# A change to a kernel

A Trainium2 kernel in Tile for eight cores. Each change is traced through the code before it is run; then its result is given, and at the end why.

## The inputs

From the reference program:

~~~python
kernel_name = 'mk_decoder_preln_d1_seqx_r8_06d996'
~~~

The reference program's inputs, by name, type and shape, before any split over the cores:

~~~text
x: bfloat16 [4, 256, 256]
ctx_1024: bfloat16 [4, 256, 128]
L0_attn_Wq: bfloat16 [256, 256]
L0_attn_Wk: bfloat16 [256, 256]
L0_attn_Wv: bfloat16 [256, 256]
L0_attn_Wo: bfloat16 [256, 256]
L0_xattn_Wq: bfloat16 [128, 128]
L0_xattn_bq: bfloat16 [128]
L0_xattn_Wk: bfloat16 [128, 128]
L0_xattn_bk: bfloat16 [128]
L0_ffn_router_w: bfloat16 [256, 64]
L0_ffn_router_bias: bfloat16 [64]
L0_ffn_wg: bfloat16 [64, 256, 64]
L0_ffn_wu: bfloat16 [64, 256, 64]
L0_ffn_wd: bfloat16 [64, 64, 256]
L0_ffn_swg: bfloat16 [2, 256, 256]
L0_ffn_swu: bfloat16 [2, 256, 256]
L0_ffn_swd: bfloat16 [2, 256, 256]
~~~

## The kernel

This version passes the check below.

~~~python
from concourse import mybir, bass
from concourse.libnrt import PhysicalAddress, get_dma_mask_from_physical
from concourse.replica_groups import logical_to_physical_core_id
BF = mybir.dt.bfloat16
F32 = mybir.dt.float32
F16 = mybir.dt.float16
FR = mybir.dt.float32r
ALU = mybir.AluOpType
ACT = mybir.ActivationFunctionType
AX = mybir.AxisListType
NEG = -1e30
def input_shard_spec():
    return {
        "x": (("core_a", "core_b"), None, None),
        "ctx_1024": (("core_a", "core_b"), None, None),
    }
def kernel(tc, ins, outs):
    nc = tc.nc
    from contextlib import ExitStack
    with ExitStack() as es:
        cst = es.enter_context(tc.tile_pool(name="cst", bufs=1))
        wk = es.enter_context(tc.tile_pool(name="wk", bufs=1))
        psS = es.enter_context(tc.tile_pool(name="psS", bufs=3, space=bass.MemoryType.PSUM))
        psM = es.enter_context(tc.tile_pool(name="psM", bufs=2, space=bass.MemoryType.PSUM))
        def T(shape, dt, name, pool=cst):
            return pool.tile(shape, dt, name=name)
        x_d = ins["x"][0]
        ctx_d = ins["ctx_1024"][0]
        SET = mybir.EngineType
        def ld(out, in_):
            nc.sync.dma_start(out=out, in_=in_)
        x_sb = T([128, 2, 256], BF, "x_sb")
        ld(x_sb[:], x_d.rearrange("(s p) d -> p s d", p=128))
        w3 = {}
        for n in ("Wq", "Wk", "Wv"):
            w3[n] = T([128, 2, 256], BF, n)
        ctx_sb = T([128, 2, 128], BF, "ctx_sb")
        xw = T([128, 2, 128], BF, "xw")
        xb = T([128, 2], BF, "xb")
        wo_sb = T([128, 2, 256], BF, "wo_sb")
        ld(w3["Wq"][:], ins["L0_attn_Wq"].rearrange("(p t) f -> p t f", t=2))
        ld(wo_sb[:], ins["L0_attn_Wo"].rearrange("(p t) f -> p t f", t=2))
        ld(w3["Wk"][:], ins["L0_attn_Wk"].rearrange("(p t) f -> p t f", t=2))
        ld(ctx_sb[:], ctx_d.rearrange("(s p) c -> p s c", p=128))
        ld(xw[:, 0, :], ins["L0_xattn_Wq"][:, :])
        ld(xw[:, 1, :], ins["L0_xattn_Wk"][:, :])
        ld(w3["Wv"][:], ins["L0_attn_Wv"].rearrange("(p t) f -> p t f", t=2))
        ld(xb[:, 0:1], ins["L0_xattn_bq"].rearrange("(p o) -> p o", o=1))
        ld(xb[:, 1:2], ins["L0_xattn_bk"].rearrange("(p o) -> p o", o=1))
        wst = {"g": T([128, 32, 256], BF, "wst_g"), "u": T([128, 32, 256], BF, "wst_u")}
        w_ex = {"g": T([128, 4, 2048], BF, "w_g"), "u": T([128, 4, 2048], BF, "w_u")}
        def load_ex(piece, nm):
            for h in range(2):
                nc.sync.dma_start(
                    out=wst[nm][64 * h : 64 * h + 64, piece * 8 : piece * 8 + 8],
                    in_=ins["L0_ffn_w" + nm][32 * h + piece * 8 : 32 * h + piece * 8 + 8].rearrange(
                        "e (p t) f -> p e (t f)", t=4
                    ),
                )
        def relayout(piece, nm):
            nc.gpsimd.tensor_copy(
                w_ex[nm][:, :, piece * 512 : piece * 512 + 512].rearrange("p t (e f) -> p t e f", f=64),
                wst[nm][:, piece * 8 : piece * 8 + 8].rearrange("p e (t f) -> p t e f", t=4),
            )
        load_ex(0, "g")
        pid_s = nc.sync.partition_id()
        par_s = pid_s % 2
        xq_sb = T([128, 1, 256], BF, "xq_sb")
        ld(xq_sb[:], x_d.rearrange("(i q) d -> i q d", q=2)[:, bass.ds(par_s, 1), :])
        load_ex(1, "g")
        load_ex(0, "u")
        load_ex(1, "u")
        rw_sb = T([128, 2, 64], BF, "rw_sb")
        nc.sync.dma_start(out=rw_sb[:], in_=ins["L0_ffn_router_w"].rearrange("(p t) f -> p t f", t=2))
        rb_sb = T([128, 64], BF, "rb_sb")
        nc.sync.dma_start(
            out=rb_sb[:],
            in_=ins["L0_ffn_router_bias"].rearrange("(o e) -> o e", o=1).to_broadcast([128, 64]),
        )
        for piece, nm in ((2, "g"), (3, "g"), (2, "u"), (3, "u")):
            load_ex(piece, nm)
        w_sh = {"g": T([128, 4, 256], BF, "sh_g"), "u": T([128, 4, 256], BF, "sh_u")}
        for nm in ("g", "u"):
            for h in range(2):
                nc.sync.dma_start(
                    out=w_sh[nm][64 * h : 64 * h + 64], in_=ins["L0_ffn_sw" + nm][h].rearrange("(p t) c -> p t c", t=4)
                )
        wd_sb = T([128, 4, 8, 256], BF, "wd_sb")
        for eg in (0, 2, 1, 3):
            nc.sync.dma_start(
                out=wd_sb[:, eg],
                in_=ins["L0_ffn_wd"].rearrange("e f d -> (e f) d").rearrange("(g p c) d -> g p c d", g=4, c=8)[eg],
            )
        sd_sb = T([128, 2, 2, 256], BF, "sd_sb")
        nc.sync.dma_start(out=sd_sb[:], in_=ins["L0_ffn_swd"].rearrange("s (c p) d -> p s c d", p=128))
        with tc.manual_schedule(engines={SET.PE, SET.Activation, SET.DVE, SET.Pool}):
            eps = T([128, 1], F32, "eps")
            nc.vector.memset(eps[:], 1e-5)
            junk = T([128, 128], BF, "junk")
            nc.vector.memset(junk[:], 0.5)
            ident = T([128, 128], BF, "ident")
            nc.gpsimd.memset(ident[:], 0.0)
            nc.gpsimd.affine_select(
                out=ident[:], in_=ident[:], compare_op=ALU.not_equal, fill=1.0, base=0, pattern=[[-1, 128]], channel_multiplier=1
            )
            cm = T([128, 128], BF, "cm")
            nc.gpsimd.memset(cm[:], 0.0)
            nc.gpsimd.affine_select(
                out=cm[:], in_=cm[:], compare_op=ALU.is_ge, fill=NEG, base=0, pattern=[[1, 128]], channel_multiplier=-1
            )
            wqp = T([128, 2, 16, 32], BF, "wqp")
            wkp = T([128, 2, 16, 32], BF, "wkp")
            nc.gpsimd.memset(wqp[:], 0.0)
            nc.gpsimd.memset(wkp[:], 0.0)
            kb4 = T([128, 4], F32, "kb4")
            nc.gpsimd.memset(kb4[:], 0.0)
            nc.gpsimd.affine_select(
                out=kb4[:], in_=kb4[:], compare_op=ALU.not_equal, fill=-1.0, base=-16, pattern=[[-32, 4]], channel_multiplier=1
            )
            nc.gpsimd.tensor_copy(wqp[:, :, :, 0:16], w3["Wq"][:].rearrange("p t (h d) -> p t h d", d=16))
            nc.gpsimd.tensor_copy(wkp[:, :, :, 0:16], w3["Wk"][:].rearrange("p t (h d) -> p t h d", d=16))
            PT = T([128, 4, 2, 512], F16, "PT")
            nc.gpsimd.memset(PT[:, :, :, 256:512], 0.0)
            identf = T([128, 128], F32, "identf")
            nc.gpsimd.tensor_copy(identf[:], ident[:])
            for piece, nm in ((0, "g"), (1, "g"), (0, "u"), (1, "u"), (2, "g"), (3, "g"), (2, "u"), (3, "u")):
                relayout(piece, nm)
            mA = T([128, 128], BF, "mA")
            nc.vector.memset(mA[:, 64:128], 0.0)
            mB = T([128, 128], BF, "mB")
            nc.vector.memset(mB[:, 0:64], NEG)
            mexp = T([128, 2, 4, 32], F16, "mexp")
            nc.vector.memset(mexp[:], 0.0)
            mexp1 = [T([128, 2, 2, 32], F16, "mexp1%d" % j) for j in range(2)]
            for j in range(2):
                nc.vector.memset(mexp1[j][:], 0.0)
            va = T([128, 2, 16, 17], F16, "va")
            nc.vector.memset(va[:, :, :, 16:17], 1.0)
            par_v = nc.vector.partition_id() % 2
            identh = T([128, 128], F16, "identh")
            nc.vector.tensor_copy(identh[:], ident[:])
            dmy = T([128, 1], F32, "dmy")
            nc.scalar.activation(dmy[:], eps[:], ACT.Sqrt)
            par_a = nc.scalar.partition_id() % 2
            def warm(ps, n):
                for _ in range(n):
                    nc.tensor.matmul(
                        ps, lhsT=junk[:], rhs=junk[:].unsqueeze(1).to_broadcast([128, 4, 128]), start=True, stop=True,
                        skip_group_check=True,
                    )
            def rstd(xin, n, nm, mid=None):
                st = T([128, n, 6], F32, "st" + nm)
                mv = T([128, n, 2], F32, "mv" + nm)
                for s in range(n):
                    nc.vector.bn_stats(out=st[:, s], in_=xin(s))
                for s in range(n):
                    nc.vector.bn_aggr(out=mv[:, s], in_=st[:, s])
                if mid:
                    mid()
                sd = T([128, n], F32, "sd" + nm)
                nc.scalar.activation(sd[:], mv[:, :, 1], ACT.Sqrt, bias=eps[:])
                rs = T([128, n], F32, "rs" + nm)
                nc.vector.reciprocal(rs[:], sd[:])
                return mv, rs
            def prefill_max(sp):
                for ii in range(2):
                    for gg in range(2):
                        for s, m in ((0, mA), (1, mB)):
                            nc.tensor.matmul(
                                sp[:, ii, gg, s], lhsT=m[:], rhs=ident[:], start=(gg == 0 and s == 0), stop=False,
                                skip_group_check=True,
                            )
            cmq = T([128, 64], BF, "cmq")
            def masks():
                nc.vector.tensor_copy(cmq[:].unsqueeze(2), cm[:].rearrange("k (i q) -> k i q", q=2)[:, :, bass.ds(par_v, 1)])
                nc.vector.tensor_copy(mA[:, 0:64], cmq[:])
                nc.vector.tensor_copy(mB[:, 64:128], cmq[:])
            mv1, rs1 = rstd(lambda s: x_sb[:, s], 2, "1", masks)
            xn = T([128, 2, 256], F16, "xn")
            for s in range(2):
                nc.vector.tensor_scalar(
                    out=xn[:, s], in0=x_sb[:, s], scalar1=mv1[:, s, 0:1], scalar2=rs1[:, s : s + 1],
                    op0=ALU.subtract, op1=ALU.mult,
                )
            nc.scalar.activation(dmy[:], rs1[:, 0:1], ACT.Exp)
            ebk = psS.tile([128, 2, 512], F32, name="S")
            warm(ebk[:, 0], 7)
            wtp = psS.tile([128, 4, 128], BF, name="S")
            for r in range(2):
                for t in range(2):
                    nc.tensor.transpose(
                        wtp[:, 2 * r + t], wo_sb[:, r].rearrange("r (p t) -> r t p", t=2)[:, t], ident[:]
                    )
            woT = T([128, 4, 128], FR, "woT")
            nc.vector.tensor_copy(woT[:], wtp[:])
            kb = T([128, 1], F32, "kb")
            nc.vector.reduce_sum(kb[:], kb4[:], axis=AX.X)
            pts = []
            xnT = T([128, 2, 256], F16, "xnT")
            xnTq = T([128, 2, 128], F16, "xnTq")
            for t in range(2):
                pt = psM.tile([128, 256], F16, name="m")
                pts.append(pt)
                for s in range(2):
                    nc.tensor.transpose(
                        pt[:, s * 128 : (s + 1) * 128], xn[:, s].rearrange("n (p t) -> n t p", t=2)[:, t], identh[:]
                    )
            for t, cp_, par in ((0, nc.scalar.copy, par_a), (1, nc.vector.tensor_copy, par_v)):
                cp_(xnTq[:, t].unsqueeze(2), pts[t][:].rearrange("p (i q) -> p i q", q=2)[:, :, bass.ds(par, 1)])
                cp_(xnT[:, t], pts[t][:])
            cps = psS.tile([128, 4, 128], BF, name="S")
            for s in range(2):
                nc.tensor.transpose(cps[:, s], ctx_sb[:, s], ident[:])
                nc.tensor.transpose(cps[:, 2 + s], xw[:, s], ident[:])
            cT = T([128, 4, 128], BF, "cT")
            nc.scalar.copy(cT[:], cps[:])
            s00 = psS.tile([128, 2, 2, 2, 128], F32, name="S")
            prefill_max(s00)
            kps = [psM.tile([128, 2, 256], F32, name="m") for _ in range(2)]
            kTs = [T([128, 256], F16, "kT%d" % k) for k in range(4)]
            qT = T([128, 4, 128], F16, "qT")
            def qk(r):
                qps = ebk[:, 1, 256 * r : 256 * r + 256].rearrange("p (g n) -> p g n", g=2)
                for gg in range(2):
                    for t in range(2):
                        nc.tensor.matmul(
                            qps[:, gg], lhsT=wqp[:, t, 8 * r + 4 * gg : 8 * r + 4 * gg + 4].rearrange("p h d -> p (h d)"),
                            rhs=xnTq[:, t], start=(t == 0), stop=(t == 1),
                        )
                for gg in range(2):
                    for t in range(2):
                        nc.tensor.matmul(
                            kps[gg][:, r], lhsT=wkp[:, t, 8 * r + 4 * gg : 8 * r + 4 * gg + 4].rearrange("p h d -> p (h d)"),
                            rhs=xnT[:, t], start=(t == 0), stop=(t == 1), skip_group_check=True,
                        )
                nc.scalar.mul(qT[:, 2 * r : 2 * r + 2], qps, 0.0625)
                if r == 0:
                    nc.vector.tensor_scalar_add(kTs[0][:], kps[0][:, 0], kb[:])
                else:
                    nc.scalar.activation(kTs[2][:], kps[0][:, 1], ACT.Identity, bias=kb[:])
                nc.scalar.activation(kTs[2 * r + 1][:], kps[1][:, r], ACT.Identity, bias=kb[:])
            def max_scores(sp, r, j):
                for gg in range(2):
                    for s in range(2):
                        for ii in range(2):
                            i = 2 * j + ii
                            nc.tensor.matmul(
                                sp[:, ii, gg, s], lhsT=qT[32 * i : 32 * i + 16, 2 * r + gg],
                                rhs=kTs[2 * r + gg][32 * i : 32 * i + 16, s * 128 : (s + 1) * 128],
                                start=False, stop=True, skip_group_check=True,
                            )
            def max_reduce(sp, r, j):
                nc.vector.tensor_reduce(
                    out=(mexp1[j][:, :, :, 16] if r else mexp[:, :, 2 * j : 2 * j + 2, 16]).rearrange("p g i -> p i g"),
                    in_=sp[:].rearrange("p i g s k -> p i g (s k)"), op=ALU.max, axis=AX.X,
                )
            qk(0)
            s01 = psS.tile([128, 2, 2, 2, 128], F32, name="S")
            prefill_max(s01)
            max_scores(s00, 0, 0)
            max_reduce(s00, 0, 0)
            qk(1)
            xbf = T([128, 2], F32, "xbf")
            nc.scalar.copy(xbf[:], xb[:])
            max_scores(s01, 0, 1)
            max_reduce(s01, 0, 1)
            vps = ebk[:, 0].rearrange("p (s d) -> p s d", s=2)
            for s in range(2):
                for t in range(2):
                    nc.tensor.matmul(
                        vps[:, s], lhsT=xnT[:, t, s * 128 : (s + 1) * 128], rhs=w3["Wv"][:, t], start=(t == 0), stop=(t == 1)
                    )
            pq = psM.tile([128, 2, 256], F32, name="m")
            for s in range(2):
                nc.tensor.matmul(pq[:, s], lhsT=cT[:, 2 + s], rhs=cT[:, 0:2].rearrange("p s n -> p (s n)"), start=True, stop=True)
            xqk = T([128, 2, 256], F32, "xqk")
            for s in range(2):
                nc.scalar.activation(xqk[:, s], pq[:, s], ACT.Identity, bias=xbf[:, s : s + 1])
            qTa = T([128, 4, 128], F16, "qTa")
            def max_transpose(src, p0, p1):
                mT = psM.tile([128, 2, 128], F16, name="m")
                for gg in range(2):
                    nc.tensor.transpose(mT[p0:p1, gg], src[:, gg].rearrange("p i c -> p (i c)"), identh[:])
                return mT
            def add_max(mT, r, p0, p1):
                nc.vector.tensor_add(
                    qTa[p0:p1, 2 * r : 2 * r + 2], mT[p0:p1], qT[p0:p1, 2 * r : 2 * r + 2]
                )
            def probs(r, j, nwarm=0):
                sp = psS.tile([128, 2, 512], F32, name="S")
                warm(sp[:, 0], nwarm)
                for ii in range(2):
                    nc.tensor.matmul(
                        sp[:, ii, 0:256].rearrange("p (g q) -> p g q", q=128)[:, :, 0:64], lhsT=ident[:],
                        rhs=cmq[:].unsqueeze(1).to_broadcast([128, 2, 64]), start=True, stop=False, skip_group_check=True,
                    )
                    nc.tensor.matmul(
                        sp[:, ii, 256:384].rearrange("p (g q) -> p g q", q=64), lhsT=ident[:],
                        rhs=cmq[:].unsqueeze(1).to_broadcast([128, 2, 64]), start=False, stop=False, skip_group_check=True,
                    )
                for gg in range(2):
                    for s, off, q0 in ((0, gg * 128, 0), (1, 256 + gg * 64, 64)):
                        for ii in range(2):
                            i = 2 * j + ii
                            nc.tensor.matmul(
                                sp[:, ii, off : off + 128 - q0], lhsT=kTs[2 * r + gg][32 * i : 32 * i + 17, s * 128 : (s + 1) * 128],
                                rhs=qTa[32 * i : 32 * i + 17, 2 * r + gg, q0:128], start=False, stop=True, skip_group_check=True,
                            )
                nc.scalar.activation(PT[:, 2 * r + j, :, 0:256], sp[:, :, 0:256], ACT.Exp, scale=4.0)
                nc.scalar.activation(
                    PT[:, 2 * r + j, :, 256:512].rearrange("p i (g z q) -> p i g z q", g=2, z=2)[:, :, :, 1],
                    sp[:, :, 256:384].rearrange("p i (g q) -> p i g q", g=2), ACT.Exp, scale=4.0,
                )
            nc.scalar.copy(va[:, :, :, 0:16], vps.rearrange("p s (h d) -> p s h d", d=16))
            s10 = psS.tile([128, 2, 2, 2, 128], F32, name="S")
            prefill_max(s10)
            max_scores(s10, 1, 0)
            ep = psM.tile([128, 2, 256], F32, name="m")
            for s in range(2):
                nc.tensor.matmul(ep[:, s], lhsT=xqk[:, 0, s * 128 : (s + 1) * 128], rhs=xqk[:, 1], start=True, stop=True)
            xm = T([128, 2], F32, "xm")
            ee = T([128, 2, 256], F32, "ee")
            xs = T([128, 2], F32, "xs")
            xr = T([128, 2], F32, "xr")
            an = T([128, 2, 256], F32, "an")
            def energy_exp(s):
                nc.scalar.activation(ee[:, s], ep[:, s], ACT.Exp, bias=xm[:, s : s + 1], accum_out=xs[:, s : s + 1])
            s11 = psS.tile([128, 2, 2, 2, 128], F32, name="S")
            prefill_max(s11)
            max_reduce(s10, 1, 0)
            nc.vector.tensor_reduce(out=xm[:], in_=ep[:], op=ALU.max, axis=AX.X, negate=True)
            for s in range(2):
                energy_exp(s)
            add_max(max_transpose(mexp, 0, 128), 0, 0, 128)
            max_scores(s11, 1, 1)
            probs(0, 0)
            max_reduce(s11, 1, 1)
            probs(0, 1)
            m10 = max_transpose(mexp1[0], 0, 64)
            nc.vector.reciprocal(xr[:], xs[:])
            def attention(s):
                nc.vector.tensor_scalar(
                    out=an[:, s], in0=ee[:, s], scalar1=xr[:, s : s + 1], scalar2=-1.0 / 256, op0=ALU.mult, op1=ALU.add
                )
            attention(0)
            add_max(m10, 1, 0, 64)
            probs(1, 0)
            add_max(max_transpose(mexp1[1], 64, 128), 1, 64, 128)
            attention(1)
            probs(1, 1)
            rwr = T([128, 2, 64], FR, "rwr")
            nc.vector.tensor_copy(rwr[:], rw_sb[:])
            atp = psM.tile([128, 2, 256], F32, name="m")
            for s in range(2):
                v = an[:, s].rearrange("m (p t) -> m t p", t=2)
                for t in range(2):
                    nc.tensor.transpose(atp[:, t, s * 128 : (s + 1) * 128], v[:, t], identf[:])
            aT = T([128, 2, 256], FR, "aT")
            nc.vector.tensor_copy(aT[:], atp[:])
            xqp = psM.tile([128, 2, 128], BF, name="m")
            for t in range(2):
                nc.tensor.transpose(xqp[:, t], xq_sb[:, 0].rearrange("r (p t) -> r t p", t=2)[:, t], ident[:])
            xqT = T([128, 2, 128], FR, "xqT")
            nc.vector.tensor_copy(xqT[:], xqp[:])
            nc.scalar.activation(dmy[:], PT[:, 3, 1, 511:512], ACT.Sqrt)
            opw = psS.tile([128, 512], F32, name="S")
            ops = opw[:, 0:272].rearrange("p (h d) -> p h d", d=17)
            def pv(part, h):
                g, i = h // 4, h % 4
                blk = PT[:, (g // 2) * 2 + i // 2, i % 2]
                if part == 0:
                    nc.tensor.matmul(
                        ops[:, h], lhsT=blk[:, (g % 2) * 128 : (g % 2) * 128 + 128], rhs=va[:, 0, h],
                        start=(h == 0), stop=False, skip_group_check=True,
                    )
                else:
                    nc.tensor.matmul(
                        ops[:, h], lhsT=blk[:, 256 + (g % 2) * 128 : 384 + (g % 2) * 128], rhs=va[:, 1, h],
                        start=False, stop=True, skip_group_check=True,
                    )
            for h in range(8):
                pv(0, h)
            for h in range(8, 16):
                pv(0, h)
            for h in range(16):
                pv(1, h)
            agx = psS.tile([128, 256], F32, name="S")
            agc = psS.tile([128, 256], F32, name="S")
            nc.tensor.matmul(agx[:], lhsT=ident[:], rhs=xq_sb[:, 0], start=True, stop=False)
            w2p = psM.tile([128, 2, 256], F32, name="m")
            for r in range(2):
                for t in range(2):
                    nc.tensor.matmul(w2p[:, r], lhsT=woT[:, 2 * r + t], rhs=aT[:, t], start=(t == 0), stop=(t == 1))
            w2 = T([128, 2, 256], FR, "w2")
            nc.scalar.copy(w2[:], w2p[:])
            rinv = T([128, 16], F32, "rinv")
            nc.vector.reciprocal(rinv[:], ops[:, :, 16])
            on = T([128, 16, 16], F16, "on")
            nc.vector.tensor_mul(on[:], ops[:, :, 0:16], rinv[:].unsqueeze(2).to_broadcast([128, 16, 16]))
            otp = psM.tile([128, 2, 128], F16, name="m")
            ov = on[:].rearrange("q h d -> q (h d)").rearrange("q (p t) -> q t p", t=2)
            for t in range(2):
                nc.tensor.transpose(otp[:, t], ov[:, t], identh[:])
            oT = T([128, 2, 128], F16, "oT")
            nc.vector.tensor_copy(oT[:], otp[:])
            oTr = T([128, 2, 128], FR, "oTr")
            nc.scalar.copy(oTr[:], otp[:])
            for t in range(2):
                nc.tensor.matmul(agx[:], lhsT=oT[:, t], rhs=wo_sb[:, t], start=False, stop=(t == 1))
            for t in range(2):
                nc.tensor.matmul(agc[:], lhsT=xqT[:, t], rhs=aT[:, t], start=(t == 0), stop=False)
            for t in range(2):
                nc.tensor.matmul(agc[:], lhsT=oTr[:, t], rhs=w2[:, t], start=False, stop=(t == 1))
            warm(opw[:], 11)
            _, rs2 = rstd(lambda s: agx[:], 1, "2")
            x1 = T([128, 256], F32, "x1")
            nc.scalar.copy(x1[:], agx[:])
            x2 = T([128, 1, 256], F32, "x2")
            nc.vector.scalar_tensor_tensor(
                out=x2[:, 0], in0=agc[:], scalar=rs2[:], in1=x1[:], op0=ALU.mult, op1=ALU.add
            )
            mv3, rs3 = rstd(lambda s: x2[:, s], 1, "3")
            xb3 = T([128, 256], BF, "xb3")
            xn3 = T([128, 256], F32, "xn3")
            for o in (xb3, xn3):
                nc.vector.tensor_scalar(
                    out=o[:], in0=x2[:, 0], scalar1=mv3[:, 0, 0:1], scalar2=rs3[:], op0=ALU.subtract, op1=ALU.mult
                )
            nc.scalar.activation(dmy[:], rs3[:], ACT.Exp)
            x3p = psM.tile([128, 4, 128], BF, name="m")
            for t in range(4):
                for h in range(2):
                    nc.tensor.transpose(
                        x3p[64 * h : 64 * h + 64, t], xb3[:].rearrange("n (p t) -> n t p", t=4)[:, t], ident[:]
                    )
            x3T = T([128, 4, 128], BF, "x3T")
            nc.vector.tensor_copy(x3T[:], x3p[:])
            x3q = psM.tile([128, 2, 128], F32, name="m")
            for t in range(2):
                nc.tensor.transpose(x3q[:, t], xn3[:].rearrange("n (p t) -> n t p", t=2)[:, t], identf[:])
            x3r = T([128, 2, 128], FR, "x3r")
            nc.scalar.copy(x3r[:], x3q[:])
            lps = psM.tile([128, 64], F32, name="m")
            def logits():
                for t in range(2):
                    nc.tensor.matmul(lps[:], lhsT=x3r[:, t], rhs=rwr[:, t], start=(t == 0), stop=(t == 1))
            def proj(sp, c0, nm, grp, cg, hook=None):
                for c in range(4):
                    if hook and c == 1:
                        hook()
                    for t in range(4):
                        for h in range(2):
                            w = w_ex[nm][64 * h : 64 * h + 64, t, grp * 1024 : grp * 1024 + 1024]
                            nc.tensor.matmul(
                                sp[:, h, c0 + c], lhsT=w.rearrange("p (m c) -> p m c", c=8)[:, :, 4 * cg + c],
                                rhs=x3T[64 * h : 64 * h + 64, t], start=(t == 0), stop=(t == 3),
                            )
            units = [(0, 0), (0, 1), (1, 0), (1, 1)]
            gps, ups, sgs, h2s = {}, {}, {}, {}
            def gate(u, hook=None):
                gps[u] = psS.tile([128, 2, 4, 128], F32, name="S")
                proj(gps[u], 0, "g", *units[u], hook)
                sgs[u] = wk.tile([128, 2, 4, 128], BF, name="sg", bufs=4)
                nc.scalar.activation(sgs[u][:], gps[u][:], ACT.Silu)
            def upm(u, hook=None):
                ups[u] = psS.tile([128, 2, 4, 128], F32, name="S")
                proj(ups[u], 0, "u", *units[u], hook)
            gps[0] = psS.tile([128, 2, 4, 128], F32, name="S")
            proj(gps[0], 0, "g", *units[0], logits)
            lmx = T([128, 1], F32, "lmx")
            nc.vector.tensor_reduce(out=lmx[:], in_=lps[:], op=ALU.max, axis=AX.X, negate=True)
            ex = T([128, 64], F32, "ex")
            nc.scalar.activation(ex[:], lps[:], ACT.Exp, bias=lmx[:])
            nc.scalar.activation(dmy[:], ex[:, 0:1], ACT.Silu)
            lb = T([128, 64], F32, "lb")
            nc.vector.tensor_add(lb[:], lps[:], rb_sb[:])
            top = T([128, 8], F32, "top")
            nc.vector.max(out=top[:], in_=lb[:])
            em = T([128, 64], F32, "em")
            es_ = T([128, 1], F32, "es_")
            nc.vector.scalar_tensor_tensor(out=em[:], in0=lb[:], scalar=top[:, 3:4], in1=ex[:], op0=ALU.is_ge, op1=ALU.mult, accum_out=es_[:])
            er = T([128, 1], F32, "er")
            nc.vector.reciprocal(er[:], es_[:])
            c8 = T([128, 64, 8], BF, "c8")
            nc.vector.tensor_scalar_mul(c8[:], em[:].unsqueeze(2).to_broadcast([128, 64, 8]), er[:])
            sp = psS.tile([128, 2, 2, 2, 128], F32, name="S")
            def shared(k, nm):
                for c in range(2):
                    for t in range(4):
                        for h in range(2):
                            nc.tensor.matmul(
                                sp[:, h, k, c], lhsT=w_sh[nm][64 * h : 64 * h + 64, t, c * 128 : (c + 1) * 128],
                                rhs=x3T[64 * h : 64 * h + 64, t], start=(t == 0), stop=(t == 3),
                            )
            shared(0, "g")
            shared(1, "u")
            cp = psM.tile([128, 4, 128], BF, name="m")
            def cps_():
                for eg in range(4):
                    nc.tensor.transpose(cp[:, eg], c8[:, eg * 16 : (eg + 1) * 16].rearrange("n e r -> n (e r)"), ident[:])
            upm(0, cps_)
            ss = T([128, 2, 2, 128], BF, "ss")
            nc.scalar.activation(ss[:], sp[:, :, 0], ACT.Silu)
            sgs[0] = wk.tile([128, 2, 4, 128], BF, name="sg", bufs=4)
            nc.scalar.activation(sgs[0][:], gps[0][:], ACT.Silu)
            hs = T([128, 2, 2, 128], BF, "hs")
            nc.vector.tensor_mul(hs[:], ss[:], sp[:, :, 1])
            ce = T([128, 4, 128], BF, "ce")
            nc.vector.tensor_copy(ce[:], cp[:])
            def hidden(u):
                grp = units[u][0]
                sgc = wk.tile([128, 2, 4, 128], BF, name="sgc", bufs=2)
                nc.vector.tensor_mul(
                    sgc[:], sgs[u][:],
                    ce[:].rearrange("p (h g) n -> p h g n", g=2)[:, :, grp].unsqueeze(2).to_broadcast([128, 2, 4, 128]),
                )
                h2s[u] = wk.tile([128, 2, 4, 128], BF, name="h2", bufs=4)
                nc.vector.tensor_mul(h2s[u][:], sgc[:], ups[u][:])
            def down(u, y_ps, d):
                grp, cg = units[u]
                for h in range(2):
                    for c in range(4):
                        nc.tensor.matmul(
                            y_ps[:], lhsT=h2s[u][:, h, c], rhs=wd_sb[:, 2 * h + grp, 4 * cg + c, d],
                            start=(u == 0 and h == 0 and c == 0), stop=False,
                        )
            for u in range(1, 4):
                hidden(u - 1)
                gate(u)
                upm(u)
            hidden(3)
            ys = []
            for part in range(2):
                d = slice(part * 128, part * 128 + 128)
                y_ps = psM.tile([128, 128], F32, name="m")
                for u in range(4):
                    down(u, y_ps, d)
                for h in range(2):
                    for c in range(2):
                        nc.tensor.matmul(
                            y_ps[:], lhsT=hs[:, h, c], rhs=sd_sb[:, h, c, d], start=False, stop=(h == 1 and c == 1)
                        )
                ys.append(T([128, 128], BF, f"y{part}"))
                nc.vector.tensor_add(ys[part][:], y_ps[:], x2[:, 0, d])
        groups = [(0, 1), (1, 1), (2, 2)]
        every = [T([128, 2 * n, 256], BF, f"every{k}") for k, (_, n) in enumerate(groups)]
        with tc.collective(replica_groups=[list(range(8))], shared_outs=[e[:] for e in every], sems=3) as cc:
            for arm in tc.SwitchCoreId([mybir.EngineType.Pool], n=128):
                rank = arm.logical % 8
                to = PhysicalAddress.from_phys(logical_to_physical_core_id(arm.logical - rank, 0))
                masks = [
                    get_dma_mask_from_physical(logical_to_physical_core_id(arm.logical - rank + r, 0), to.phys)
                    for r in range(8)
                ]
                k = min(rank // 2, 2)
                for part in range(2):
                    cc.remote_dma(
                        every[k][:, rank - 2 * groups[k][0], part * 128 : part * 128 + 128], ys[part][:],
                        remote_sem=cc.sems[k], pid=to.pnc, routing_id=to.rid, dma_engine_mask=masks[rank],
                    )
                if rank == 0:
                    for k, (b, n) in enumerate(groups):
                        total = 2 * sum(m.bit_count() for m in masks[2 * b : 2 * b + 2 * n])
                        cc.wait_inc(cc.sems[k], total, acquire=[every[k][:]])
        with tc.If(pid_s == 0):
            for k, (b, n) in enumerate(groups):
                nc.sync.dma_start(
                    out=outs[0][b : b + n].rearrange("b (i q) d -> i b (q d)", q=2),
                    in_=every[k][:].rearrange("i (b q) d -> i b (q d)", q=2),
                )
~~~

## The check

Each version is built for the chip and then run in the instruction-level simulator with its race detector on. The run must end, and the outputs must be finite and agree with the reference within bounds. A version can fail by a data race, a semaphore race, a deadlock, NaN or inf, wrong values, a read of memory that it has not written, or a refusal by the build. The simulator fills memory that was never written with NaN and refuses most reads of bytes that still belong to an earlier tile. Tile gives a tile its slot at its first write; tiles of one tag take their slots in the order in which the code first writes them, while other ready work may be reordered; a deadlock over slots is found when the kernel is built.

## Change 1, to the kernel above

~~~diff
--- before.py
+++ after.py
@@ -427,15 +427,16 @@
                     out=o[:], in0=x2[:, 0], scalar1=mv3[:, 0, 0:1], scalar2=rs3[:], op0=ALU.subtract, op1=ALU.mult
                 )
             nc.scalar.activation(dmy[:], rs3[:], ACT.Exp)
-            x3p = psM.tile([128, 4, 128], BF, name="m")
+            x3p = [psM.tile([128, 2, 128], BF, name="m") for _ in range(2)]
+            x3T = [T([128, 2, 128], BF, f"x3T{k}") for k in range(2)]
             for t in range(4):
                 for h in range(2):
                     nc.tensor.transpose(
-                        x3p[64 * h : 64 * h + 64, t], xb3[:].rearrange("n (p t) -> n t p", t=4)[:, t], ident[:]
-                    )
-            x3T = T([128, 4, 128], BF, "x3T")
-            nc.vector.tensor_copy(x3T[:], x3p[:])
-            x3q = psM.tile([128, 2, 128], F32, name="m")
+                        x3p[t // 2][64 * h : 64 * h + 64, t % 2], xb3[:].rearrange("n (p t) -> n t p", t=4)[:, t], ident[:]
+                    )
+            nc.vector.tensor_copy(x3T[0][:], x3p[0][:])
+            nc.scalar.copy(x3T[1][:], x3p[1][:])
+            x3q = psS.tile([128, 2, 128], F32, name="S")
             for t in range(2):
                 nc.tensor.transpose(x3q[:, t], xn3[:].rearrange("n (p t) -> n t p", t=2)[:, t], identf[:])
             x3r = T([128, 2, 128], FR, "x3r")
@@ -444,16 +445,16 @@
             def logits():
                 for t in range(2):
                     nc.tensor.matmul(lps[:], lhsT=x3r[:, t], rhs=rwr[:, t], start=(t == 0), stop=(t == 1))
-            def proj(sp, c0, nm, grp, cg, hook=None):
+            def proj(sp, c0, nm, grp, cg, hook=None, at=1):
                 for c in range(4):
-                    if hook and c == 1:
+                    if hook and c == at:
                         hook()
                     for t in range(4):
                         for h in range(2):
                             w = w_ex[nm][64 * h : 64 * h + 64, t, grp * 1024 : grp * 1024 + 1024]
                             nc.tensor.matmul(
                                 sp[:, h, c0 + c], lhsT=w.rearrange("p (m c) -> p m c", c=8)[:, :, 4 * cg + c],
-                                rhs=x3T[64 * h : 64 * h + 64, t], start=(t == 0), stop=(t == 3),
+                                rhs=x3T[t // 2][64 * h : 64 * h + 64, t % 2], start=(t == 0), stop=(t == 3),
                             )
             units = [(0, 0), (0, 1), (1, 0), (1, 1)]
             gps, ups, sgs, h2s = {}, {}, {}, {}
@@ -464,7 +465,7 @@
                 nc.scalar.activation(sgs[u][:], gps[u][:], ACT.Silu)
             def upm(u, hook=None):
                 ups[u] = psS.tile([128, 2, 4, 128], F32, name="S")
-                proj(ups[u], 0, "u", *units[u], hook)
+                proj(ups[u], 0, "u", *units[u], hook, 2)
             gps[0] = psS.tile([128, 2, 4, 128], F32, name="S")
             proj(gps[0], 0, "g", *units[0], logits)
             lmx = T([128, 1], F32, "lmx")
@@ -490,56 +491,74 @@
                         for h in range(2):
                             nc.tensor.matmul(
                                 sp[:, h, k, c], lhsT=w_sh[nm][64 * h : 64 * h + 64, t, c * 128 : (c + 1) * 128],
-                                rhs=x3T[64 * h : 64 * h + 64, t], start=(t == 0), stop=(t == 3),
+                                rhs=x3T[t // 2][64 * h : 64 * h + 64, t % 2], start=(t == 0), stop=(t == 3),
                             )
             shared(0, "g")
             shared(1, "u")
             cp = psM.tile([128, 4, 128], BF, name="m")
             def cps_():
                 for eg in range(4):
-                    nc.tensor.transpose(cp[:, eg], c8[:, eg * 16 : (eg + 1) * 16].rearrange("n e r -> n (e r)"), ident[:])
+                    for h in range(2):
+                        k = slice(64 * h, 64 * h + 64)
+                        nc.tensor.transpose(
+                            cp[:, eg, k], c8[k, eg * 16 : (eg + 1) * 16].rearrange("n e r -> n (e r)"), ident[k, k]
+                        )
             upm(0, cps_)
+            sgs[0] = wk.tile([128, 2, 4, 128], BF, name="sg", bufs=4)
+            nc.scalar.activation(sgs[0][:], gps[0][:], ACT.Silu)
             ss = T([128, 2, 2, 128], BF, "ss")
             nc.scalar.activation(ss[:], sp[:, :, 0], ACT.Silu)
-            sgs[0] = wk.tile([128, 2, 4, 128], BF, name="sg", bufs=4)
-            nc.scalar.activation(sgs[0][:], gps[0][:], ACT.Silu)
-            hs = T([128, 2, 2, 128], BF, "hs")
-            nc.vector.tensor_mul(hs[:], ss[:], sp[:, :, 1])
             ce = T([128, 4, 128], BF, "ce")
             nc.vector.tensor_copy(ce[:], cp[:])
-            def hidden(u):
-                grp = units[u][0]
-                sgc = wk.tile([128, 2, 4, 128], BF, name="sgc", bufs=2)
+            hs = T([128, 2, 2, 128], BF, "hs")
+            sgcs = {}
+            def scaled(u):
+                sgcs[u] = wk.tile([128, 2, 4, 128], BF, name="sgc", bufs=3)
                 nc.vector.tensor_mul(
-                    sgc[:], sgs[u][:],
-                    ce[:].rearrange("p (h g) n -> p h g n", g=2)[:, :, grp].unsqueeze(2).to_broadcast([128, 2, 4, 128]),
-                )
-                h2s[u] = wk.tile([128, 2, 4, 128], BF, name="h2", bufs=4)
-                nc.vector.tensor_mul(h2s[u][:], sgc[:], ups[u][:])
+                    sgcs[u][:], sgs[u][:],
+                    ce[:].rearrange("p (h g) n -> p h g n", g=2)[:, :, units[u][0]].unsqueeze(2).to_broadcast([128, 2, 4, 128]),
+                )
+            def hidden(u, pieces=1):
+                n = 2 // pieces
+                h2s[u] = []
+                for k in range(pieces):
+                    t = T([128, n, 4, 128], BF, f"h2_{u}_{k}")
+                    nc.vector.tensor_mul(t[:], sgcs[u][:, k * n : k * n + n], ups[u][:, k * n : k * n + n])
+                    h2s[u] += [t[:, h] for h in range(n)]
             def down(u, y_ps, d):
                 grp, cg = units[u]
                 for h in range(2):
                     for c in range(4):
                         nc.tensor.matmul(
-                            y_ps[:], lhsT=h2s[u][:, h, c], rhs=wd_sb[:, 2 * h + grp, 4 * cg + c, d],
-                            start=(u == 0 and h == 0 and c == 0), stop=False,
+                            y_ps[:], lhsT=h2s[u][h][:, c], rhs=wd_sb[:, 2 * h + grp, 4 * cg + c, d],
+                            start=False, stop=(u == 3 and h == 1 and c == 3),
                         )
-            for u in range(1, 4):
-                hidden(u - 1)
-                gate(u)
-                upm(u)
-            hidden(3)
+            scaled(0)
+            nc.vector.tensor_mul(hs[:], ss[:], sp[:, :, 1])
+            hidden(0)
+            gate(1)
+            upm(1)
+            scaled(1)
+            hidden(1)
+            gate(2)
+            gate(3)
+            upm(2)
+            scaled(2)
+            hidden(2)
+            scaled(3)
+            upm(3)
+            hidden(3, 2)
             ys = []
             for part in range(2):
                 d = slice(part * 128, part * 128 + 128)
                 y_ps = psM.tile([128, 128], F32, name="m")
-                for u in range(4):
-                    down(u, y_ps, d)
                 for h in range(2):
                     for c in range(2):
                         nc.tensor.matmul(
-                            y_ps[:], lhsT=hs[:, h, c], rhs=sd_sb[:, h, c, d], start=False, stop=(h == 1 and c == 1)
+                            y_ps[:], lhsT=hs[:, h, c], rhs=sd_sb[:, h, c, d], start=(h == 0 and c == 0), stop=False
                         )
+                for u in range(4):
+                    down(u, y_ps, d)
                 ys.append(T([128, 128], BF, f"y{part}"))
                 nc.vector.tensor_add(ys[part][:], y_ps[:], x2[:, 0, d])
         groups = [(0, 1), (1, 1), (2, 2)]
~~~

### Trace

1. Hunks in order.
 - `x3p` becomes two psM tiles `[128, 2, 128]` BF (512 B each). `x3T` becomes two SBUF tiles, copied one on DVE and one on ACT. `x3q` moves from tag "m" to psS tag "S".
 - `proj` gains `at=1` and reads `x3T[t // 2][..., t % 2]`. `upm` passes 2. `shared` gets the same new index.
 - `cps_` becomes eight transposes: input partitions 0:64 or 64:128, output `cp[:, eg, k]`, identity `ident[k, k]`.
 - The `sgs[0]` Silu goes before `ss`. The `hs` multiply moves after `scaled(0)`.
 - `hidden` splits into `scaled` (tag sgc, 3 slots) and `hidden` (h2 tiles now in `cst`).
 - `down` loses its start and gains the stop. The gate/up order is unrolled. The shared part now opens the `y_ps` group.

2. psM slots (two, one bank each). First writes near the change run w2p, otp, x3p[0], x3p[1], lps, cp, y_ps 0, y_ps 1. x3p[0] needs w2p free, whose reader is `nc.scalar.copy(w2[:], w2p[:])`. x3p[1] needs otp free, read by the `oT` and `oTr` copies. lps needs x3p[0] free, through the DVE copy to `x3T[0]`. cp needs x3p[1] free, through the ACT copy. y_ps 0 needs lps free (`lmx`, `ex`, `lb`), and y_ps 1 needs cp free (`ce`). Each reader is issued ahead of the write that needs it, so no cycle forms.

3. psS slots (three, two banks each): opw, agx, agc, x3q, gps0, sp, ups0, gps1, ups1, gps2, gps3, ups2, ups3. x3q needs opw, last used by `warm(opw[:], 11)` after the `rinv` and `on` reads. gps0 needs agx (the bn_stats and `x1` reads). sp needs agc (`x2`). ups0 needs x3q, read by the `x3r` copy. gps1 needs gps0 (the `sgs[0]` Silu). ups1 needs sp, read by `ss` and by the moved `hs`.

4. Could the moved `hs` hold ups1 in a cycle? The DVE order is ce, scaled(0), hs, hidden(0). ce needs only the transposes inside `upm(0)`, and scaled(0) needs the Silu of gps0. None needs gate(1) or upm(1). Later, gps2 needs ups0 (hidden(0)), gps3 needs gps1 (its Silu inside `gate(1)`), ups2 needs ups1 (`hidden(1)`, issued before gate(2)), and ups3 needs gps2 (the Silu in `gate(2)`). All are issued earlier, so the slots drain.

5. wk slots: sg has four tiles for four units. sgc has three; the fourth, in `scaled(3)`, reuses that of unit 0, whose reader `hidden(0)` is long issued. h2 moves 8 KiB from wk to cst (2+2+2+1+1), and sgc adds 2 KiB. The big tiles (wst 32, w_ex 32, wd 16, PT 8, shared weights 6 KiB) leave wide room, so space is no issue.

6. Do the new names hold what is read? `x3T[t // 2][64h:64h+64, t % 2]` at t=0 is tile 0 column 0, at t=1 tile 0 column 1, at t=3 tile 1 column 1. The transposes write the same pair. `h2s[u]` for u=0 has n=2 and entries `t[:, 0]`, `t[:, 1]`. For u=3, pieces=2, n=1: k=0 covers `[:, 0:1]`, k=1 covers `[:, 1:2]`, and the list again holds two `[128, 4, 128]` views. `h2s[u][h][:, c]` is 128×128, matching the old operand.

7. The `y_ps` group: the first matmul is h=0, c=0 of the shared part with `start=True`. Sixteen... the exact count is 4 shared plus 4×8 = 36 matmuls, the last being u=3, h=1, c=3 with `stop=True`. One start opens one bank and nothing else starts there, so the sum is the same set of terms in another order.

8. Now `cps_`. For eg=0, h=0 the input is `c8[0:64, 0:16]` as 64×128, the identity is 64×64 at partitions 0:64, and the output is `cp[:, 0, 0:64]`, 128 partitions by 64 columns. For h=1 the input is partitions 64:128, the identity `ident[64:128, 64:128]` (ones on its diagonal), and the output `cp[:, 0, 64:128]`. Shapes agree, pairs are 2-byte, even and 4-byte aligned, and the values equal the full transpose. The last pair, eg=3, writes columns 384:448 and 448:512 of the same tile.

9. Which array tiles are these? h=0 contracts over partitions 0–63 and h=1 over 64–127, so they are two different row tiles. Both write all four quadrants of `cp`, which is 4×128×2 = 1024 B, one bank. The Trainium skill's PSUM page says different row tiles cannot access the same bank at the same time, that software must keep them apart, and that two such writes into one bank × quadrant raise the collision error. Its TensorE page has matmuls on distinct row groups running concurrently, starting about 4 ns apart.

10. Does anything separate the two? The loop puts h=0 and h=1 back to back with no read between them, and disjoint columns do not help within a bank. Tile gives two TensorE instructions queue order only, which it states is not enough across row tiles. In-order finishing does not stop the streams overlapping.

11. Do other half-height matmuls have the same shape? `proj` writes `sp[:, h, c0 + c]`: one h is 4×128×4 = 2048 B, so h picks the bank. `shared` writes `sp[:, h, k, c]`, likewise one bank per h. `max_scores` and `probs` put `ii` in separate banks. The old `cps_` contracted all 128 rows, a single row tile. The x3p transposes also contract all 128 rows and vary only the output columns of the array. So only the new `cps_` mixes row tiles of one tiling mode in one bank with only queue order between them.

12. The slot order, space, values and accumulation close. The one open fault is `cp`, where four pairs of transposes from row tiles 0 and 64 enter one bank unordered, on every schedule because PE order is fixed. The forecast is a PSUM bank conflict reported as a race in `upm(0)`. The remaining doubt is whether the detector follows row tiles for transposes.

Verdict before the run: it fails with a data race (chance of passing: 23 in 100).

### Result

The version failed with a data race.

~~~text
concourse.bass_interp.WorkerRaceCondition: Worker process crashed during simulation: 1 (exit code 1), 2 (exit code 1), 3 (exit code 1), 4 (exit code 1), 5 (exit code 1), 6 (exit code 1), 7 (exit code 1), 8 (exit code 1)
Worker 1 raised bass_rust.PsumBankConflict: PSUM bank conflict (core 0): PE WRITE(m_694) and the earlier PE WRITE(m_694) both use PSUM bank 6, partitions 0-31, and nothing orders them: the earlier instruction is PE instruction #614 and engine PE is only synchronized with PE instructions through #468. PSUM collision: two Tensor Engine matmuls from different row tiles (stationary operands at SBUF partitions 0 and 64, tiling mode 64x128) write the same PSUM bank quadrant (partitions 0-127 and 0-127) without ordering. The PE array runs different row tiles of one tiling mode concurrently; on trn2 t [cut]
Prior Instruction I-712 :  PE Matmult out=[dt.bfloat16@m_694_set:[[512, 128], [1, 64]]] in=[dt.bfloat16@ident_171_set:[[128, 64], [1, 64]], dt.bfloat16@c8_659_set:[[512, 64], [1, 128]]] start_tensor_calc=True stop_tensor_calc=True is_transpose=True tile_size=(64, 128) tile_position=(0, 0) ldweights=False  layer=timed_kernel
Current Instruction I-713 :  PE Matmult out=[dt.bfloat16@m_694_set+64:[[512, 128], [1, 64]]] in=[dt.bfloat16@ident_171_set+8256:[[128, 64], [1, 64]], dt.bfloat16@c8_659_set+32768:[[512, 64], [1, 128]]] start_tensor_calc=True stop_tensor_calc=True is_transpose=True tile_size=(64, 128) tile_position=(64, 0) ldweights=False  layer=timed_kernel
Prior Instruction Traceback:
File "kernel.py", line 506, in kernel
upm(0, cps_)
File "kernel.py", line 468, in upm
proj(ups[u], 0, "u", *units[u], hook, 2)
File "kernel.py", line 451, in proj
hook()
File "kernel.py", line 503, in cps_
nc.ten
~~~

## Trying a fix

Steps 9 and 10 found this fault: `m_694` is `cp`, I-712 and I-713 are the h=0 and h=1 transposes of eg=0, at tile positions (0, 0) and (64, 0), both in PSUM bank 6. Each h needs its own bank, which keeps the half-height transposes.

~~~diff
--- before.py
+++ after.py
@@ -496,5 +496,5 @@
             shared(0, "g")
             shared(1, "u")
-            cp = psM.tile([128, 4, 128], BF, name="m")
+            cp = [psM.tile([128, 4, 64], BF, name="m") for _ in range(2)]
             def cps_():
                 for eg in range(4):
@@ -502,5 +502,5 @@
                         k = slice(64 * h, 64 * h + 64)
                         nc.tensor.transpose(
-                            cp[:, eg, k], c8[k, eg * 16 : (eg + 1) * 16].rearrange("n e r -> n (e r)"), ident[k, k]
+                            cp[h][:, eg], c8[k, eg * 16 : (eg + 1) * 16].rearrange("n e r -> n (e r)"), ident[k, k]
                         )
             upm(0, cps_)
@@ -510,5 +510,6 @@
             nc.scalar.activation(ss[:], sp[:, :, 0], ACT.Silu)
             ce = T([128, 4, 128], BF, "ce")
-            nc.vector.tensor_copy(ce[:], cp[:])
+            for h in range(2):
+                nc.vector.tensor_copy(ce[:, :, 64 * h : 64 * h + 64], cp[h][:])
             hs = T([128, 2, 2, 128], BF, "hs")
             sgcs = {}
~~~

`cp[0]` and `cp[1]` are live together, so the row tiles at 0 and 64 write different banks. The new risk is the extra psM tile: `cp[1]` waits for `lps`, whose readers `lmx`, `ex` and `lb` are issued earlier. The two `y_ps` tiles then wait for the two `ce` copies, issued before them. No cycle forms, and no bank is added. A fault hidden behind this one is the remaining doubt, a small one. Chance of passing: 89 in 100.

The patched version passed the check.

The patched version passed, so the run confirms that separate PSUM tiles remove the conflict and that the slots drain; it was not run on a chip. The patch cures the fault and keeps the half-height transposes. It gives up the single `ce` copy and the psM slot that `cp` left free: `y_ps` 0 now waits for a `ce` copy instead of `lps`. No other printed place writes one bank from different row tiles of one tiling mode with only queue order between them.

## Why change 1 failed

The rule that decides the case is on the Trainium skill's PSUM page: TensorE writes from different row tiles of one tiling mode may not enter one bank × quadrant unordered, and disjoint columns do not help. Before the change, `cps_` contracted all 128 rows, a single row tile, so queue order was enough.

A chip would likely be harmed: the page reports error 1004 at 4 or more fp32 columns per matmul, and each output here fills 32 four-byte words. That measurement does not name transposes, and this kernel was not run on a chip.

The trace in hindsight. The forecast of the trace was right. Steps 8 to 11 hold and decided it: two row tiles, one 1024 B tile in one bank, queue order only, and no other place with that shape.

Step 12's doubt, whether the detector follows row tiles for transposes, is settled: both reported instructions carry `is_transpose=True`. The patched version keeps the rest of the change, and its pass fits the slot order, accumulation and values of steps 2 to 7, except that `cp` now takes two psM slots.

To carry over. When a full-height transpose or matmul is split into pieces whose operands start at different SBUF partitions, check that no two row tiles of one tiling mode write one PSUM bank × quadrant with only queue order between them. A PSUM tile for each row tile is the simple way; disjoint columns of one bank are not enough.
